# A change to a kernel

A Trainium2 kernel in raw Bass. Each change is traced through the code before it is run; then its result is given, and at the end why.

## The inputs

From the reference program:

~~~python
kernel_name = 'mk_macaron_d1_jaxref_r8_6e2d94'
~~~

The reference program's inputs, by name, type and shape:

~~~text
L0_attn_x: float32 [1, 2048, 128]
L0_attn_norm1_w: float32 [128]
L0_attn_norm1_b: float32 [128]
L0_attn_norm2_w: float32 [128]
L0_attn_norm2_b: float32 [128]
L0_attn_wq: float32 [128, 128]
L0_attn_wk: float32 [128, 128]
L0_attn_wv: float32 [128, 128]
L0_attn_wo: float32 [128, 128]
L0_attn_w1: float32 [512, 128]
L0_attn_b1: float32 [512]
L0_attn_w2: float32 [128, 512]
L0_attn_b2: float32 [128]
L0_attn_ls1: float32 [128]
L0_attn_ls2: float32 [128]
L0_ffn_Wr: float32 [128, 8]
L0_ffn_Wu: float32 [7, 128, 512]
L0_ffn_Wg: float32 [7, 128, 512]
L0_ffn_Wd: float32 [7, 512, 128]
L0_ffn_Wu_s: float32 [128, 512]
L0_ffn_Wg_s: float32 [128, 512]
L0_ffn_Wd_s: float32 [512, 128]
~~~

## The kernel

This version passes the check below. Parts that the changes do not touch are left out, as marked.

~~~python
import numpy as np
import concourse.bass as bass
from concourse import mybir
from contextlib import ExitStack
fp32 = mybir.dt.float32
bf16 = mybir.dt.bfloat16
u32 = mybir.dt.uint32
i32 = mybir.dt.int32
ALU = mybir.AluOpType
ACT = mybir.ActivationFunctionType
AX = mybir.AxisListType
P = 128
D = 128
SEQ = 2048
NT = SEQ // P
CH = 4
NCH = NT // CH
HID = 512
HC = HID // P
NE = 8
NX = NE - 1
NS = (SEQ + NX * (P - 1)) // P
PAST = NS * P
EPS = 1e-5
HEADS = 16
HD = D // HEADS
WINDOW = 125
NEG = -1e30
class Chain:
    def __init__(self, eng, sem):
        self.eng, self.sem, self.n = eng, sem, 0
    def mark(self, ins):
        self.n += 1
        ins.then_inc(self.sem, 1)
        return self.n
    def link(self, ins):
        self.eng.wait_ge(self.sem, self.mark(ins))
class Consts:
    IDENT = 0
    BEFORE = IDENT + P
    IOTA8 = BEFORE + P
    KTILE = IOTA8 + NE
    ITILE = KTILE + NT
    HALF = ITILE + NS * (NX - 1)
    WIDTH = HALF + NT
def const_tables():
    c = np.zeros((P, Consts.WIDTH), np.float32)
    r = np.arange(P)
    c[:, Consts.IDENT:Consts.IDENT + P] = np.eye(P)
    c[:, Consts.BEFORE:Consts.BEFORE + P] = r[:, None] < r[None, :]
    c[:, Consts.IOTA8:Consts.IOTA8 + NE] = np.arange(NE) - NE
    c[:, Consts.KTILE:Consts.KTILE + NT] = np.arange(NT) * P
    c[:, Consts.ITILE:Consts.HALF] = np.repeat(np.arange(NS), NX - 1)
    c[:, Consts.HALF:] = -0.5
    inv = (1.0 / np.float32(10000.0) ** (np.arange(0, HD, 2, dtype=np.float32) / HD)).astype(np.float32)
    ang = np.outer(np.arange(SEQ, dtype=np.float32), inv).astype(np.float32)
    ang = np.concatenate([ang, ang], axis=1)
    sign = np.where(np.arange(HD) < HD // 2, -1.0, 1.0)
    cos = np.repeat(np.cos(ang).T, HEADS, axis=0).astype(np.float32)
    sin = np.repeat((np.sin(ang) * sign).T, HEADS, axis=0).astype(np.float32)
    q, k = np.arange(P)[:, None], np.arange(2 * P)[None, :] - P
    ok = (q - k >= 0) & (q - k < WINDOW)
    mask = np.where(ok, 0.0, NEG).astype(np.float32)
    masks = np.concatenate([mask, mask[:, :P].T, mask[:, P:].T], axis=1)
    return c, cos, sin, masks
class SharedExpert:
    def __init__(self, nc, ctx, tag, W, hT, x_sb, lo, hi, pU, pG, pY, sg):
        def sem(name):
            return ctx.enter_context(nc.semaphore(f"{tag}_shared_{name}"))
        self.W, self.hT, self.x_sb, self.pU, self.pG, self.pY, self.sg = W, hT, x_sb, pU, pG, pY, sg
        self.lo, self.n, self.steps = lo, hi - lo, (hi - lo) * HC
        self.bufs = min(2, hi - lo)
        self.aT = ctx.enter_context(nc.sbuf_tensor(f"{tag}_shared_aT", [P, self.bufs * HC, 512], fp32))
        self.up_done = sem("up_done")
        self.silu_done = sem("silu_done")
        self.a_ready = sem("a_ready")
        self.down_done = sem("down_done")
        self.added = sem("added")
    def rows(self, c):
        return slice(512 * (self.lo + c), 512 * (self.lo + c) + 512)
    def pe_up(self, pe, k):
        c, j = divmod(k, HC)
        if k >= 2:
            pe.wait_ge(self.a_ready, k - 1)
        pe.matmul(self.pG[k % 2], self.W.Wgs[:, P * j:P * j + P], self.hT[:, self.rows(c)], start=True, stop=True)
        pe.matmul(self.pU[k % 2], self.W.Wus[:, P * j:P * j + P], self.hT[:, self.rows(c)], start=True,
                  stop=True).then_inc(self.up_done, 1)
    def pe_down(self, pe, c):
        pe.wait_ge(self.a_ready, HC * c + HC)
        if c >= 1:
            pe.wait_ge(self.added, c)
        b = HC * (c % self.bufs)
        for t in range(CH):
            for j in range(HC):
                last = pe.matmul(self.pY[:, P * t:P * t + P], self.aT[:, b + j, P * t:P * t + P], self.W.Wds[:, j, :],
                                 start=j == 0, stop=j == HC - 1)
        last.then_inc(self.down_done, 1)
    def act_silu(self, act, k):
        act.wait_ge(self.up_done, k + 1)
        if k >= 2:
            act.wait_ge(self.a_ready, k - 1)
        act.activation(self.sg[:, k % 2, :], self.pG[k % 2], ACT.Silu).then_inc(self.silu_done, 1)
    def dve_mult(self, dve, k):
        c, j = divmod(k, HC)
        dve.wait_ge(self.silu_done, k + 1)
        if c >= self.bufs:
            dve.wait_ge(self.down_done, c - self.bufs + 1)
        dve.tensor_tensor(self.aT[:, HC * (c % self.bufs) + j, :], self.pU[k % 2], self.sg[:, k % 2, :], ALU.mult
                          ).then_inc(self.a_ready, 1)
    def dve_add(self, dve, c):
        dve.wait_ge(self.down_done, c + 1)
        x = self.x_sb[:, CH * (self.lo + c):CH * (self.lo + c) + CH, :]
        dve.scalar_tensor_tensor(x, self.pY.rearrange("p (t d) -> p t d", d=D), 0.5, x, ALU.mult, ALU.add
                                 ).then_inc(self.added, 1)
FRONT = 2
FRONT_STEPS = HC * FRONT + 2
BACK = NCH - 1
GATHERED_AHEAD = 1
def gather_results(pool, C, z, gathered, g):
    for t in range(CH * g, CH * g + CH):
        pool.indirect_dma_start(z[:, t, :], None, C.ys_dram,
                                bass.IndirectOffsetOnAxis(C.get_at[:, t:t + 1], 0)).then_inc(gathered[g], 16)
def moe(nc, C, W, x_sb, z, tag, x_in, x_out):
    first = x_in is not None
    NORM_FROM = 0 if first else NCH - 1
    ctx = ExitStack()
    with ctx:
        def sb(name, shape, dt=fp32):
            return ctx.enter_context(nc.sbuf_tensor(f"{tag}_{name}", shape, dt))
        def sem(name):
            return ctx.enter_context(nc.semaphore(f"{tag}_{name}"))
        bank = [ctx.enter_context(nc.psum_tensor(f"{tag}_bank{k}", [P, 512], fp32)) for k in range(8)]
        pX = bank[0]
        pR = bank[1]
        pU, pG = bank[2:4], bank[4:6]
        pAT = bank[6]
        pY = [bank[7], bank[1]]
        stats = sb("stats", [P, NT, 6])
        mv = sb("mv", [P, NT, 2])
        rstd = sb("rstd", [P, NT])
        h = C.h
        hT = C.hT
        lg = sb("lg", [P, NT, NE])
        top = sb("top", [P, NT])
        ex = sb("ex", [P, NT, NE])
        prob, get_at = C.prob, C.get_at
        onehot = sb("onehot", [P, NT + 1, NE], bf16)
        cnt = sb("cnt", [P, NE, NT])
        tiles = sb("tiles", [P, NE])
        ends = sb("ends", [P, NE])
        base = sb("base", [P, NE])
        ones8 = sb("ones8", [P, NE])
        slot = sb("slot", [P, NT])
        put_at = sb("put_at", [P, NT], u32)
        past = sb("past", [1, NS, NX - 1])
        eidf = sb("eidf", [1, NS])
        eid = sb("eid", [1, NS], i32)
        sg = sb("sg", [P, 2, HID])
        xs = sb("xs", [P, NS, D])
        xsT = sb("xsT", [P, 2, P])
        a = sb("a", [P, 2, HID])
        eT = sb("eT", [P, 2, HC, P])
        ys = sb("ys", [P, 4, D])
        shared = SharedExpert(nc, ctx, tag, W, hT, x_sb, 0, BACK if first else NCH, [b[:, :] for b in pU], [b[:, :] for b in pG],
                              pY[0][:, :], sg)
        s_x = [sem(f"x_loaded{g}") for g in range(NCH)]
        s_v = sem("dve_chain")
        s_vareps = sem("var_ready")
        s_rstd = sem("rstd_ready")
        s_h = sem("h_ready")
        s_tr = sem("h_transposed")
        s_hT = sem("hT_ready")
        s_lg = sem("logits_done")
        s_ex_in = sem("exp_input")
        s_ex = sem("exp_done")
        s_oh = sem("onehot_ready")
        s_rank = sem("ranks_done")
        s_put_at = sem("put_at_ready")
        s_eid = sem("eid_ready")
        s_scat = sem("rows_scattered")
        s_xs = [sem(f"sorted_loaded{k}") for k in range(4)]
        e_tr = sem("sorted_transposed")
        e_xsT = sem("xsT_ready")
        e_up = sem("expert_up_done")
        e_silu = sem("expert_silu_done")
        e_a = sem("expert_a_ready")
        e_at = sem("expert_a_transposed")
        e_eT = sem("eT_ready")
        e_dn = sem("expert_down_done")
        e_y = sem("expert_y_ready")
        s_ys = [sem(f"y_stored{k}") for k in range(4)]
        gathered = C.gathered[tag]
        combined = sem("combined")
        s_out = sem("out_stored")
        load_parts = [(0, 2), (2, 6), (6, 14), (14, NS)]
        hs_rows = C.hs_dram.rearrange("(t p) d -> p t d", p=P)
        ys_rows = C.ys_dram.rearrange("(t p) d -> p t d", p=P)
        block = ctx.enter_context(nc.Block())
        @block.sync
        def _(sp):
            if first:
                for g in range(NCH):
                    sp.dma_start(x_sb[:, CH * g:CH * g + CH, :],
                                 x_in.rearrange("(t p) d -> p t d", p=P)[:, CH * g:CH * g + CH, :]
                                 ).then_inc(s_x[g], 16)
                C.load_moe_weights(sp)
                C.load_block_weights(sp)
            sp.wait_ge(s_scat, 16 * NT)
            for k, (lo, hi) in enumerate(load_parts):
                sp.dma_start(xs[:, lo:hi, :], hs_rows[:, lo:hi, :]).then_inc(s_xs[k], 16)
            for i in range(NS):
                sp.wait_ge(e_y, i + 1)
                sp.dma_start(ys_rows[:, i, :], ys[:, i % 4, :]).then_inc(s_ys[i % 4], 16)
            if not first:
                out_rows = x_out.rearrange("(t p) d -> p t d", p=P)
                for g in range(NCH):
                    sp.wait_ge(combined, CH * (g + 1))
                    sp.dma_start(out_rows[:, CH * g:CH * g + CH, :], x_sb[:, CH * g:CH * g + CH, :]
                                 ).then_inc(s_out, 16)
                sp.wait_ge(s_out, 16 * NCH)
        @block.gpsimd
        def _(pool):
            pool.wait_ge(C.s_const, 16)
            for g in range(NORM_FROM, NCH):
                pool.wait_ge(s_vareps, g - NORM_FROM + 1)
                pool.tensor_tensor(rstd[:, CH * g:CH * g + CH], mv[:, CH * g:CH * g + CH, 1],
                                   C.c[:, Consts.HALF:Consts.HALF + CH], ALU.pow).then_inc(s_rstd, 1)
            if first:
                pool.wait_ge(C.s_zeroed, 16 * 2)
            pool.wait_ge(s_put_at, 1)
            for t in range(NT):
                pool.indirect_dma_start(C.hs_dram, bass.IndirectOffsetOnAxis(put_at[:, t:t + 1], 0),
                                        h[:, t, :], None).then_inc(s_scat, 16)
            for k in range(4):
                pool.wait_ge(s_ys[k], 16 * len(range(k, NS, 4)))
            for g in range(GATHERED_AHEAD if first else NCH):
                gather_results(pool, C, z, gathered, g)
        @block.scalar
        def _(act):
            if first:
                C.load_consts(act)
            def evac_hT(n):
                g = NORM_FROM + n
                act.wait_ge(s_tr, n + 1)
                act.activation(hT[:, 512 * g:512 * g + 512], [pX, pAT][g % 2][:, :], ACT.Copy).then_inc(s_hT, 1)
            if first:
                evac_hT(0)
                evac_hT(1)
                shared.act_silu(act, 0)
                evac_hT(2)
                shared.act_silu(act, 1)
                evac_hT(3)
            else:
                shared.act_silu(act, 0)
                evac_hT(0)
                shared.act_silu(act, 1)
            act.wait_ge(s_ex_in, 1)
            act.activation(ex[:, :, :], lg[:, :, :], ACT.Exp).then_inc(s_ex, 1)
            for k in range(2, FRONT_STEPS):
                shared.act_silu(act, k)
            def evac_xsT(i):
                act.wait_ge(e_tr, i + 1)
                act.activation(xsT[:, i % 2, :], pX[:, 0:P], ACT.Copy).then_inc(e_xsT, 1)
            def store_y(i):
                act.wait_ge(e_dn, i + 1)
                if i >= 4:
                    act.wait_ge(s_ys[i % 4], 16 * (i // 4))
                act.activation(ys[:, i % 4, :], pY[i % 2][:, 0:P], ACT.Copy).then_inc(e_y, 1)
            evac_xsT(0)
            evac_xsT(1)
            for i in range(NS):
                act.wait_ge(e_up, i + 1)
                if i >= 2:
                    act.wait_ge(e_a, i - 1)
                else:
                    act.wait_ge(shared.a_ready, FRONT_STEPS)
                act.activation(sg[:, i % 2, :], pG[i % 2][:, :], ACT.Silu).then_inc(e_silu, 1)
                if i >= 2:
                    store_y(i - 2)
                if i + 2 < NS:
                    evac_xsT(i + 2)
            store_y(NS - 2)
            store_y(NS - 1)
            act.wait_ge(e_a, NS)
            for k in range(FRONT_STEPS, shared.steps):
                shared.act_silu(act, k)
        @block.vector
        def _(dve):
            ch = Chain(dve, s_v)
            if first:
                C.make_consts(nc, dve)
            dve.memset(ones8[:, :], 1.0)
            dve.memset(onehot[:, NT, :], 0.0)
            def statistics(g):
                if first:
                    dve.wait_ge(s_x[g], 16)
                for t in range(CH * g, CH * g + CH):
                    last = dve.bn_stats(stats[:, t, :], x_sb[:, t, :])
                ch.link(last)
                for t in range(CH * g, CH * g + CH):
                    last = dve.bn_aggr(mv[:, t, :], stats[:, t, :])
                ch.link(last)
                dve.tensor_scalar(mv[:, CH * g:CH * g + CH, 1], mv[:, CH * g:CH * g + CH, 1], EPS, None,
                                  ALU.add).then_inc(s_vareps, 1)
            def normalize(g):
                dve.wait_ge(s_rstd, g - NORM_FROM + 1)
                for t in range(CH * g, CH * g + CH):
                    dve.tensor_scalar(h[:, t, :], x_sb[:, t, :], mv[:, t, 0:1], rstd[:, t:t + 1],
                                      ALU.subtract, ALU.mult).then_inc(s_h, 1)
            statistics(NORM_FROM)
            for g in range(NORM_FROM, NCH):
                if g + 1 < NCH:
                    statistics(g + 1)
                normalize(g)
            plog = pR[:, 0:NT * NE].rearrange("p (t e) -> p t e", e=NE)
            dve.wait_ge(s_lg, 1)
            ch.link(dve.tensor_reduce(top[:, :], plog, AX.X, ALU.max))
            dve.tensor_tensor(lg[:, :, :], plog, top[:, :].unsqueeze(2).to_broadcast([P, NT, NE]),
                              ALU.subtract).then_inc(s_ex_in, 1)
            dve.wait_ge(s_ex_in, 1)
            ch.link(dve.tensor_scalar(cnt[:, :, :].rearrange("p e t -> p (e t)"),
                                      lg[:, :, :].rearrange("p t e -> p (t e)"), 0.0, -float(NE),
                                      ALU.is_ge, ALU.mult))
            cand = cnt[:, :, :].rearrange("p e t -> p (e t)").rearrange("p (t e) -> p t e", e=NE)
            iota = C.c[:, Consts.IOTA8:Consts.IOTA8 + NE].unsqueeze(1).to_broadcast([P, NT, NE])
            ch.link(dve.tensor_tensor(cand, cand, iota, ALU.add))
            ch.link(dve.tensor_reduce(top[:, :], cand, AX.X, ALU.min))
            ch.link(dve.tensor_scalar(top[:, :], top[:, :], float(NE), None, ALU.add))
            dve.tensor_tensor(onehot[:, 0:NT, :], iota, top[:, :].unsqueeze(2).to_broadcast([P, NT, NE]),
                              ALU.is_equal).then_inc(s_oh, 1)
            dve.wait_ge(s_ex, 1)
            ch.link(dve.tensor_reduce(prob[:, :], ex[:, :, :], AX.X, ALU.add))
            ch.link(dve.reciprocal(prob[:, :], prob[:, :]))
            shared.dve_mult(dve, 0)
            shared.dve_mult(dve, 1)
            ranks = pR[:, 256:256 + (NT + 1) * NE].rearrange("p (t e) -> p t e", e=NE)
            dve.wait_ge(s_rank, 1)
            ch.link(dve.tensor_copy(tiles[:, :], ranks[:, NT, :]))
            ch.link(dve.tensor_tensor(cnt[:, :, :], tiles[:, :].unsqueeze(2).to_broadcast([P, NE, NT]),
                                      C.c[:, Consts.KTILE:Consts.KTILE + NT].unsqueeze(1).to_broadcast([P, NE, NT]),
                                      ALU.is_gt))
            ch.link(dve.tensor_reduce(tiles[:, :], cnt[:, :, :], AX.X, ALU.add))
            ch.link(dve.tensor_tensor_scan(ends[:, :], ones8[:, :], tiles[:, :], 0.0, ALU.mult, ALU.add))
            ch.link(dve.tensor_tensor(base[:, :], ends[:, :], tiles[:, :], ALU.subtract))
            ch.link(dve.tensor_scalar(base[:, :], base[:, :], float(P), None, ALU.mult))
            ch.link(dve.memset(base[:, NX:NE], float(PAST)))
            ch.link(dve.tensor_tensor(ex[:, :, :], ranks[:, 0:NT, :],
                                      base[:, :].unsqueeze(1).to_broadcast([P, NT, NE]), ALU.add))
            ch.link(dve.tensor_tensor(ex[:, :, :], ex[:, :, :], onehot[:, 0:NT, :], ALU.mult))
            ch.link(dve.tensor_reduce(slot[:, :], ex[:, :, :], AX.X, ALU.add))
            dve.tensor_copy(put_at[:, :], slot[:, :]).then_inc(s_put_at, 1)
            ch.link(dve.tensor_scalar(get_at[:, :], slot[:, :], float(PAST), None, ALU.min))
            ch.link(dve.tensor_tensor(past[:, :, :],
                                      C.c[0:1, Consts.ITILE:Consts.HALF].rearrange("p (i e) -> p i e", e=NX - 1),
                                      ends[0:1, 0:NX - 1].unsqueeze(1).to_broadcast([1, NS, NX - 1]), ALU.is_ge))
            ch.link(dve.tensor_reduce(eidf[:, :], past[:, :, :], AX.X, ALU.add))
            dve.tensor_copy(eid[:, :], eidf[:, :]).then_inc(s_eid, 1)
            for k in range(2, FRONT_STEPS):
                shared.dve_mult(dve, k)
                if k % HC == 2 and k > HC:
                    shared.dve_add(dve, k // HC - 1)
            shared.dve_add(dve, FRONT - 1)
            def evac_eT(i):
                dve.wait_ge(e_at, i + 1)
                dve.tensor_copy(eT[:, i % 2, :, :], pAT[:, :].rearrange("p (c r) -> p c r", r=P)).then_inc(e_eT, 1)
            for i in range(NS):
                if i >= 2:
                    evac_eT(i - 2)
                dve.wait_ge(e_silu, i + 1)
                dve.tensor_tensor(a[:, i % 2, :], pU[i % 2][:, :], sg[:, i % 2, :], ALU.mult).then_inc(e_a, 1)
            evac_eT(NS - 2)
            evac_eT(NS - 1)
            def combine(g):
                dve.wait_ge(gathered[g], 16 * CH)
                dve.wait_ge(shared.added, g + 1)
                for t in range(CH * g, CH * g + CH):
                    dve.scalar_tensor_tensor(x_sb[:, t, :], z[:, t, :], prob[:, t:t + 1], x_sb[:, t, :],
                                             ALU.mult, ALU.add).then_inc(combined, 1)
            for k in range(FRONT_STEPS, shared.steps):
                shared.dve_mult(dve, k)
                if not first and k == HC * NCH - 1:
                    combine(0)
                if k % HC == 2 and k > HC * (FRONT + 1):
                    shared.dve_add(dve, k // HC - 1)
            if not first:
                combine(1)
                combine(2)
            shared.dve_add(dve, shared.n - 1)
            if not first:
                combine(3)
        @block.tensor
        def _(pe):
            ident = C.c[:, Consts.IDENT:Consts.IDENT + P]
            if first:
                pe.wait_ge(C.s_const, 16)
                pe.wait_ge(C.s_bits, 3)
            def turn(n):
                g = NORM_FROM + n
                pe.wait_ge(s_h, CH * n + CH)
                if n >= 2:
                    pe.wait_ge(s_hT, n - 1)
                for j in range(CH):
                    last = pe.transpose([pX, pAT][g % 2][:, P * j:P * j + P], h[:, CH * g + j, :], ident)
                last.then_inc(s_tr, 1)
            def logits(g):
                if g >= NORM_FROM:
                    pe.wait_ge(s_hT, g - NORM_FROM + 1)
                for t in range(CH * g, CH * g + CH):
                    last = pe.matmul(pR[:, NE * t:NE * t + NE], hT[:, P * t:P * t + P], W.Wr[:, :],
                                     start=True, stop=True)
                if g == NCH - 1:
                    last.then_inc(s_lg, 1)
            if first:
                turn(0)
                turn(1)
                pe.wait_ge(C.s_w[0], 16)
                logits(0)
                pe.wait_ge(C.s_w[1], 16 * 3)
                shared.pe_up(pe, 0)
                turn(2)
                logits(1)
                shared.pe_up(pe, 1)
                turn(3)
                logits(2)
            else:
                shared.pe_up(pe, 0)
                for g in range(NCH - 1):
                    logits(g)
                turn(0)
                shared.pe_up(pe, 1)
            logits(NCH - 1)
            def rank():
                pe.wait_ge(s_oh, 1)
                R = pR[:, 256:256 + (NT + 1) * NE]
                pe.matmul(R, C.before[:, :], onehot[:, :, :].rearrange("p t e -> p (t e)"), start=True, stop=False)
                for s in range(NT):
                    last = pe.matmul(R[:, NE * (s + 1):].rearrange("p (t e) -> p t e", e=NE), C.ones[:, :],
                                     onehot[:, s, :].unsqueeze(1).to_broadcast([P, NT - s, NE]),
                                     start=False, stop=s == NT - 1)
                last.then_inc(s_rank, 1)
            rank()
            for k in range(2, FRONT_STEPS):
                shared.pe_up(pe, k)
                if k % HC == 1:
                    shared.pe_down(pe, k // HC - 1)
            def expert_transpose(i):
                for k, (lo, hi) in enumerate(load_parts):
                    if i == lo:
                        pe.wait_ge(s_xs[k], 16)
                if i >= 1:
                    pe.wait_ge(e_xsT, i)
                pe.transpose(pX[:, 0:P], xs[:, i, :], ident).then_inc(e_tr, 1)
            expert = []
            def load_experts():
                regs = [pe.alloc_register(f"{tag}_expert{i}") for i in range(NS)]
                pe.load(regs, eid[0:1, 0:NS])
                expert.extend(pe.snap(x, donate=True, min_val=0, max_val=NX - 1) for x in regs)
            def expert_up(i):
                e = expert[i]
                pe.wait_ge(e_xsT, i + 1)
                if i >= 2:
                    pe.wait_ge(e_a, i - 1)
                else:
                    pe.wait_ge(shared.a_ready, FRONT_STEPS - 1 + i)
                pe.matmul(pG[i % 2][:, :], xsT[:, i % 2, :], W.Wg[:, bass.ds(e * HID, HID)], start=True, stop=True)
                pe.matmul(pU[i % 2][:, :], xsT[:, i % 2, :], W.Wu[:, bass.ds(e * HID, HID)], start=True,
                          stop=True).then_inc(e_up, 1)
            def expert_aT(i):
                pe.wait_ge(e_a, i + 1)
                if i >= 1:
                    pe.wait_ge(e_eT, i)
                for c in range(HC):
                    last = pe.transpose(pAT[:, P * c:P * c + P], a[:, i % 2, P * c:P * c + P], ident)
                last.then_inc(e_at, 1)
            def expert_down(i):
                e = expert[i]
                pe.wait_ge(e_eT, i + 1)
                if i >= 2:
                    pe.wait_ge(e_y, i - 1)
                for c in range(HC):
                    last = pe.matmul(pY[i % 2][:, 0:P], eT[:, i % 2, c, :], W.Wd[:, bass.ds(e * HID + c * P, P)],
                                     start=c == 0, stop=c == HC - 1)
                last.then_inc(e_dn, 1)
            pe.wait_ge(s_eid, 1)
            load_experts()
            pe.wait_ge(shared.added, FRONT)
            if first:
                pe.wait_ge(C.s_w[2], 16 * 3)
            expert_transpose(0)
            expert_transpose(1)
            expert_up(0)
            for i in range(NS):
                if i + 1 < NS:
                    expert_up(i + 1)
                if i + 2 < NS:
                    expert_transpose(i + 2)
                expert_aT(i)
                if i >= 1:
                    expert_down(i - 1)
            expert_down(NS - 1)
            for k in range(FRONT_STEPS, shared.steps):
                shared.pe_up(pe, k)
                if k % HC == 1:
                    pe.wait_ge(e_y, NS)
                    shared.pe_down(pe, k // HC - 1)
            pe.wait_ge(e_y, NS)
            shared.pe_down(pe, shared.n - 1)
def layer_norm(dve, ch, src, stats, mv, dst, s_var, s_rstd, rstd, lo, hi, nth, s_done=None):
    for t in range(lo, hi):
        last = dve.bn_stats(stats[:, t, :], src[:, t, :])
    ch.link(last)
    for t in range(lo, hi):
        last = dve.bn_aggr(mv[:, t, :], stats[:, t, :])
    ch.link(last)
    dve.tensor_scalar(mv[:, lo:hi, 1], mv[:, lo:hi, 1], EPS, None, ALU.add).then_inc(s_var, 1)
    dve.wait_ge(s_rstd, nth + 1)
    for t in range(lo, hi):
# ... lines 518 to 523 left out
SH = 2
SPT = HEADS // SH
NK = NT * SPT
LAG = 16
VALUES_AFTER = 2
MAX_AT, V_AT = 10.5, 16.0
OUT_AT = (-1, 2, 3)
NORM2_AT = (5.0, 7.0, 9.5)
NORM_AT = (-14, -10, -7)
TURN_AT = (0, 0.2, 2.5, 2.5)
PROJ_AT = ((6, 7, 14, 15), (1.5, 2.5, 7, 8), (6, 7, 14, 15), (6, 7, 14, 15))
SPLIT_AT = ((9.2, 17.2, 0), (4.7, 10.2, 0), (9.2, 17.2, 0), (9.2, 17.2, 0))
MROW = HD * 6
Q_PARTS = (0, 0, 1, 1, 0, 2)
K_PARTS = (0, 1, 0, 1, 2, 0)
def attention_timeline():
# ... lines 540 to 544 left out
    for t in range(NT):
# ... lines 546 to 551 left out
        for s in range(3):
            ev.append((done + OUT_AT[s], 3, ("out", t, s)))
        if t % CH == CH - 1 and t < NT - 1:
            c = t // CH
            for s in range(2):
                ev.append((done + NORM2_AT[s], 3, ("norm", c, 3 + s)))
            ev.append((done + NORM2_AT[2], 3, ("turn2", c)))
    for c in range(NCH):
        base = SPT * CH * (c - 1)
        for s in range(3):
            ev.append((base + (NORM_AT[s] if c else s - 3), 3, ("norm", c, s)))
        ev.append((base + TURN_AT[c], 3, ("turn", c)))
        for s, at in enumerate(PROJ_AT[c]):
            ev.append((base + at, 3, ("proj", c, s)))
        for which in range(2):
# ... lines 567 to 570 left out
            free = base + LAG + 1 + SPT * which
            ev.append((max(ready, free) if c else base + 27 - 0.1 * which, 3, ("stack", c, which)))
    ev.sort(key=lambda e: e[:2])
    return [e[2] for e in ev]
def attention(nc, A, C, W, x_sb, z):
    ctx = ExitStack()
    with ctx:
        def sb(name, shape, dt=fp32):
            return ctx.enter_context(nc.sbuf_tensor(f"att_{name}", shape, dt))
        def sem(name):
            return ctx.enter_context(nc.semaphore(f"att_{name}"))
        pS = [ctx.enter_context(nc.psum_tensor(f"att_scores{k}", [P, SH, 2 * P], fp32)) for k in range(3)]
        pT = [ctx.enter_context(nc.psum_tensor(f"att_turned{k}", [P, SH, 2, P], fp32)) for k in range(3)]
        pO = ctx.enter_context(nc.psum_tensor("att_out", [P, 512], fp32))
        pM = ctx.enter_context(nc.psum_tensor("att_jobs", [P, 512], fp32))
        def flat_bank(p):
            return p[:, :, :].rearrange("p i k -> p (i k)") if len(p.shape) == 3 else \
                p[:, :, :, :].rearrange("p i s k -> p (i s k)")
        sg = sb("shared_sg", [P, 2, HID])
        shared = SharedExpert(nc, ctx, "att", W, C.hT, x_sb, BACK, NCH, [flat_bank(pS[0]), flat_bank(pS[1])],
                              [flat_bank(pT[0]), flat_bank(pT[1])], flat_bank(pS[2]), sg)
        proj_bank = {("proj", 0, 1): flat_bank(pT[2]), ("proj", 0, 2): pO[:, :]}
# ... lines 593 to 638 left out
        splits = {e: n for n, e in enumerate(e for e in timeline if e[0] == "split")}
        first = timeline.index(("scores", 0))
        early, main = timeline[:first], timeline[first:]
        STACKED = 16 * len(Q_PARTS)
        def split_part(eng, ch, c, which, i):
# ... lines 644 to 658 left out
        def walk(events, does):
            for e in events:
                if e[0] in does:
                    does[e[0]](*e[1:])
        block = ctx.enter_context(nc.Block())
        @block.sync
        def _(sp):
            def load_rotary(c):
                for k, name in enumerate(("cos_table", "sin_table")):
                    sp.dma_start(rot[:, c % 2, k, :], A[name][:, 512 * c:512 * c + 512]).then_inc(s_rot[c % 2], 16)
            stack_fill = A["stack_fill"].bitcast(bf16)
            def fill(k):
                zero = stack_fill[0:1, :].rearrange("a (h n) -> a h n", n=512)
                ones = stack_fill[1:2, :].rearrange("a (h n) -> a h n", n=512)
                rest = P - MROW - 3
                sp.dma_start(qs[MROW:P, k, :, :], zero.to_broadcast([P - MROW, HEADS, 512])).then_inc(s_fill[k], 16)
                sp.dma_start(ks[MROW:MROW + 3, :, k, :], ones.to_broadcast([3, HEADS, 512])).then_inc(s_fill[k], 16)
                sp.dma_start(ks[MROW + 3:P, :, k, :], zero.to_broadcast([rest, HEADS, 512])).then_inc(s_fill[k], 16)
            def stack(c, which):
                sp.wait_ge(s_split[which], c + 1)
                if c >= 2 and which == 0:
                    sp.wait_ge(s_T, SPT * CH * (c - 1))
                    zero = stack_fill[0:1, :].rearrange("a (h n) -> a h n", n=512)
                    sp.dma_start(qs[MROW:MROW + 3, c % 2, :, :], zero.to_broadcast([3, HEADS, 512])
                                 ).then_inc(s_fill[c % 2], 16)
                if c >= 2 and which == 1:
                    sp.wait_ge(s_T, SPT * (CH * (c - 1) + 1))
                to = qs[:, c % 2, :, :] if which == 0 else ks[:, :, c % 2, :]
                for m, k in enumerate((Q_PARTS, K_PARTS)[which]):
                    sp.dma_start(to[HD * m:HD * m + HD, :, :], split[which][:, k, :]).then_inc(s_stack[which], 16)
                if which == (c > 0) and c + 2 < NCH:
                    load_rotary(c + 2)
            def max_rows(t):
                c, j = divmod(t, CH)
                sp.wait_ge(s_free, job[("max_turn", t)] + 1)
                for k in range(3):
                    sp.dma_start(qs[MROW + k:MROW + k + 1, c % 2, :, P * j:P * j + P],
                                 mrows[HEADS * k:HEADS * k + HEADS, t % 2, :]).then_inc(s_mr[t % 2], 16)
# ... lines 697 to 705 left out
            def norm(c, s):
                if s in (2, 4):
                    return
                norms[0] += 1
                pool.wait_ge(s_var, norms[0])
                pool.tensor_tensor(rstd[:, CH * c:CH * c + CH], mv[:, CH * c:CH * c + CH, 1],
                                   C.c[:, Consts.HALF:Consts.HALF + CH], ALU.pow).then_inc(s_rstd, 1)
            def do_split(c, which, i):
                if (c, which) != (0, 1):
                    split_part(pool, ch, c, which, i)
            def max_split(t):
                pool.wait_ge(s_max, HEADS * (t + 1))
                m, (p1, p2, p3) = mx[:, t % 4, :], (mparts[:, t % 2, HEADS * k:HEADS * k + HEADS] for k in range(3))
                ch.link(pool.tensor_copy(p1, m))
                ch.link(pool.tensor_tensor(mrest[:, :], m, p1, ALU.subtract))
                ch.link(pool.tensor_copy(p2, mrest[:, :]))
                pool.tensor_tensor(p3, mrest[:, :], p2, ALU.subtract).then_inc(s_ms, 1)
# ... lines 723 to 730 left out
        def _(act):
            def turn(c):
                act.wait_ge(s_full, job[("turn", c)] + 1)
                act.activation(hT[:, 512 * c:512 * c + 512], pM[:, :], ACT.Identity,
                               scale=W.n1w[:, 0:1], bias=W.n1b[:, 0:1]).then_inc(s_free, 1)
            def v(t):
                act.wait_ge(s_full, job[("v", t)] + 1)
                if t >= 3:
                    act.wait_ge(s_PV, SPT * (t - 1))
                act.activation(va[:, t % 3, :, 0:HD], pM[:, 0:P].rearrange("p (h d) -> p h d", d=HD),
                               ACT.Copy).then_inc(s_free, 1)
            def max_turn(t):
                act.wait_ge(s_full, job[("max_turn", t)] + 1)
                if t >= 2:
                    act.wait_ge(s_mr[t % 2], 48 * (t // 2))
                act.activation(mrows[:, t % 2, :], pM[:, 0:P // 2].bitcast(bf16)[0:3 * HEADS, :], ACT.Copy
                               ).then_inc(s_free, 1)
            def out(t, s):
                if s == 0:
                    act.wait_ge(s_PV, SPT * (t + 1))
                    if t >= 1:
                        act.wait_ge(s_full, job[("out", t - 1, 0)] + 1)
                    act.activation(oT[:, :, :], pO[:, :].rearrange("p (s q) -> p s q", q=P), ACT.Copy
                                   ).then_inc(s_oe, 1)
                if s == 1:
                    act.wait_ge(s_full, job[("out", t, 1)] + 1)
                    act.activation(oo[:, :], pM[:, 0:P], ACT.Copy).then_inc(s_free, 1)
            def turned(k):
                act.wait_ge(s_T, k + 1)
                if k >= 4:
                    act.wait_ge(s_PV, k - 3)
                if k < SPT:
                    src, dst = pT[k % 3][:, :, 1, :], pt[:, k % 4, :, 1, :]
                else:
                    src, dst = pT[k % 3][:, :, :, :], pt[:, k % 4, :, :, :]
                act.activation(dst, src, ACT.Exp).then_inc(s_exp, 1)
            def turn2(c):
                act.wait_ge(s_full, job[("turn2", c)] + 1)
                act.activation(hT[:, 512 * c:512 * c + 512], pM[:, :], ACT.Identity,
                               scale=W.n2w[:, 0:1], bias=W.n2b[:, 0:1]).then_inc(s_free, 1)
            for k in range(HC):
                shared.act_silu(act, k)
            walk(early, {"turn": turn})
            act.wait_ge(s_va, 1)
# ... lines 775 to 777 left out
        def _(dve):
            ch = Chain(dve, s_v)
            norms = [0]
            def norm(c, s):
# ... lines 782 to 790 left out
                if s in (1, 2, 4):
                    dve.wait_ge(s_rstd, norms[0])
                    for t in range(lo, hi):
                        src, dst = (x_sb[:, t, :], z[:, t, :]) if s == 1 else (z[:, t, :], h[:, t, :])
                        last = dve.tensor_scalar(dst, src, mv[:, t, 0:1], rstd[:, t:t + 1],
                                                 ALU.subtract, ALU.mult)
# ... lines 797 to 800 left out
                if s == 3:
                    dve.wait_ge(s_free, job[("out", c * CH + CH - 1, 2)] + 1)
                src = x_sb if s == 0 else z
                for t in range(lo, hi):
                    last = dve.bn_stats(stats[:, t, :], src[:, t, :])
# ... lines 806 to 811 left out
            def proj(c, s):
                dve.wait_ge(s_full, job[("proj", c, s)] + 1)
                dve.wait_ge(s_rot[c % 2], 32 * (c // 2 + 1))
                if c >= 1:
                    dve.wait_ge(s_split[s // 2], c)
                src = proj_bank.get(("proj", c, s), pM[:, :])
                dve.scalar_tensor_tensor(part[:, s // 2, s % 2, :], src, HD ** -0.5 if s < 2 else 1.0,
                                         rot[:, c % 2, s % 2, :], ALU.mult, ALU.mult).then_inc(s_rope, 1)
                dve.wait_ge(s_rope, 4 * c + s + 1)
                dve.sem_inc(s_free, 1)
# ... lines 822 to 834 left out
            def scores(k):
                t = k // SPT
                dve.wait_ge(s_S, k + 1)
                for i in range(SH):
                    n = SH * k + i
                    head = n % HEADS
                    if n >= 4:
                        dve.wait_ge(s_max, n - 3)
                    if t >= 4 and head == 0:
                        dve.wait_ge(s_ms, t - 3)
                    keys = slice(0, 2 * P) if t else slice(P, 2 * P)
                    dve.tensor_tensor_reduce(junk[:, n % 4, keys], pS[k % 3][:, i, keys],
                                             C.masks32[:, keys], 1.0, -3e38, ALU.add, ALU.max,
                                             mx[:, t % 4, head:head + 1]).then_inc(s_max, 1)
            def do_split(c, which, i):
                if (c, which) == (0, 1):
                    split_part(dve, ch, c, which, i)
# ... lines 852 to 854 left out
            ch.link(dve.tensor_tensor(W.woT[:, :], W.woT[:, :], W.ls1[:, :], ALU.mult))
            shared.dve_mult(dve, 0)
            shared.dve_mult(dve, 1)
            norm(0, 0)
            shared.dve_mult(dve, 2)
            norm(0, 1)
            shared.dve_mult(dve, 3)
            norm(0, 2)
            rest = early[early.index(("norm", 0, 2)) + 1:]
# ... lines 864 to 870 left out
        def _(pe):
            ident = C.c[:, Consts.IDENT:Consts.IDENT + P]
            nth_norm = {}
            for e in timeline:
                if e[0] == "norm" and e[2] in (2, 4):
                    nth_norm[e[1], e[2]] = len(nth_norm) + 1
            def start(e):
                if e in proj_bank:
                    return
                if e == ("proj", 0, 3):
                    pe.wait_ge(s_free, job[("proj", 0, 0)] + 1)
                elif job[e] >= 1:
                    pe.wait_ge(s_free, job[e])
            def turn(c):
                start(("turn", c))
                pe.wait_ge(s_h, nth_norm[c, 2])
                for j in range(CH):
                    last = pe.transpose(pM[:, P * j:P * j + P], h[:, CH * c + j, :], ident)
                last.then_inc(s_full, 1)
            def turn2(c):
                start(("turn2", c))
                pe.wait_ge(s_h, nth_norm[c, 4])
                for j in range(CH):
                    last = pe.transpose(pM[:, P * j:P * j + P], h[:, CH * c + j, :], ident)
                last.then_inc(s_full, 1)
            def proj(c, s):
                start(("proj", c, s))
                pe.matmul(proj_bank.get(("proj", c, s), pM[:, :]), (W.wqT, W.wqrT, W.wkT, W.wkrT)[s][:, :], hT[:, 512 * c:512 * c + 512],
                          start=True, stop=True).then_inc(s_full, 1)
            def v(t):
                start(("v", t))
                pe.matmul(pM[:, 0:P], hT[:, P * t:P * t + P], W.wvT[:, :], start=True, stop=True
                          ).then_inc(s_full, 1)
            def max_turn(t):
                start(("max_turn", t))
                pe.wait_ge(s_ms, t + 1)
                pe.transpose(pM[:, 0:P // 2].bitcast(bf16)[0:3 * HEADS, :], mparts[:, t % 2, :], C.identb[:, :]
                             ).then_inc(s_full, 1)
            def out(t, s):
                start(("out", t, s))
                if s == 0:
                    pe.wait_ge(s_oe, t + 1)
                    for j in range(HEADS // 4):
                        last = pe.transpose(pM[:, P * j:P * j + P], oT[:, j, :], ident)
                    last.then_inc(s_full, 1)
                if s == 1:
                    pe.transpose(pM[:, 0:P], o[:, :], ident).then_inc(s_full, 1)
                if s == 2:
                    pe.matmul(pM[:, 0:P], oo[:, :], W.woT[:, :], start=True, stop=True).then_inc(s_full, 1)
            def key_tile(t):
                return slice(P * (t % (2 * CH)), P * (t % (2 * CH)) + P)
            def scores(k):
# ... lines 923 to 930 left out
                for i in range(SH):
# ... lines 932 to 935 left out
                    if t % (2 * CH):
                        last = pe.matmul(dst, q, keys[:, key_tile(t - 1).start:key_tile(t).stop], start=True, stop=True)
                    else:
                        if t:
                            pe.matmul(dst[:, 0:P], q, keys[:, key_tile(t - 1)], start=True, stop=True)
                        last = pe.matmul(dst[:, P:], q, keys[:, key_tile(t)], start=True, stop=True)
                last.then_inc(s_S, 1)
            def turned(k):
# ... lines 944 to 947 left out
                if k >= 3:
                    pe.wait_ge(s_exp, k - 2)
                sides = (0, 1) if t else (1,)
                dst = pT[k % 3]
                mask = C.masksT[:, :].rearrange("p (s q) -> p s q", q=P)[:, sides[0]:, :]
                pe.matmul(dst[:, :, sides[0]:, :], C.identb[:, :],
                          mask.unsqueeze(1).to_broadcast([P, SH, len(sides), P]), start=True, stop=False)
                for i in range(SH):
                    head = (SH * k + i) % HEADS
                    keys = ks[:, head, :, :].rearrange("p c n -> p (c n)")
                    for s in sides:
                        last = pe.matmul(dst[:, i, s, :], keys[:, key_tile(t - 1 + s)],
                                         qs[:, c % 2, head, P * j:P * j + P], start=False,
                                         stop=i == SH - 1 and s == 1)
                last.then_inc(s_T, 1)
            def values(k):
                t = k // SPT
                if k == 0:
                    pe.wait_ge(s_free, job[("v", 0)] + 1)
                if k % SPT == 0 and t >= 1:
                    pe.wait_ge(s_free, job[("v", t)] + 1)
                    pe.wait_ge(s_oe, t)
# ... lines 970 to 980 left out
            for k in range(HC):
                shared.pe_up(pe, k)
            pe.wait_ge(C.s_w2, 16 * C.N_W2)
            projected = early.index(("proj", 0, 3)) + 1
# ... lines 985 to 989 left out
def ffn(nc, C, W, x_sb, z):
    ctx = ExitStack()
    with ctx:
        def sb(name, shape, dt=fp32):
            return ctx.enter_context(nc.sbuf_tensor(f"ffn_{name}", shape, dt))
        def sem(name):
            return ctx.enter_context(nc.semaphore(f"ffn_{name}"))
        bank = [ctx.enter_context(nc.psum_tensor(f"ffn_bank{k}", [P, 512], fp32)) for k in range(8)]
# ... lines 998 to 1009 left out
        s_hT = sem("hT_ready")
        s_w = sem("w2_scaled")
        s_xz = sem("residual_ready")
        s_up = sem("up_done")
# ... lines 1014 to 1016 left out
        NK = NCH * HC
        norms = [NCH - 1] + list(range(NCH - 1))
        block = ctx.enter_context(nc.Block())
        @block.gpsimd
        def _(pool):
            ch = Chain(pool, s_p)
            def pow(n):
                lo = CH * norms[n]
                pool.wait_ge(s_var, n + 1)
                pool.tensor_tensor(rstd[:, lo:lo + CH], mv[:, lo:lo + CH, 1],
                                   C.c[:, Consts.HALF:Consts.HALF + CH], ALU.pow).then_inc(s_rstd, 1)
            def residual(g):
                xg = x_sb[:, CH * g:CH * g + CH, :]
                ch.link(pool.tensor_tensor(xg, xg, z[:, CH * g:CH * g + CH, :], ALU.add))
                pool.tensor_tensor(xg, xg, W.b2[:, :].unsqueeze(1).to_broadcast([P, CH, D]), ALU.add).then_inc(s_xz, 1)
# ... lines 1032 to 1041 left out
        def _(dve):
            ch = Chain(dve, s_v)
            def norm(n, src):
                layer_norm(dve, ch, src, stats, mv, h, s_var, s_rstd, rstd, CH * norms[n], CH * norms[n] + CH, n, s_h)
            norm(0, z)
            dve.tensor_tensor(W.w2T[:, :, :], W.w2T[:, :, :], W.ls2[:, :].unsqueeze(1).to_broadcast([P, HC, D]),
                              ALU.mult).then_inc(s_w, 1)
            for g in range(NCH):
                dve.wait_ge(s_dn, g + 1)
                dve.wait_ge(s_xz, g + 1)
                xg = x_sb[:, CH * g:CH * g + CH, :]
                dve.tensor_tensor(xg, pY[g % 2][:, :].rearrange("p (t d) -> p t d", d=D), xg, ALU.add).then_inc(s_add, 1)
                if g < NCH - 1:
                    dve.wait_ge(s_add, g + 1)
                    norm(g + 1, x_sb)
        @block.scalar
        def _(act):
            def turned(n):
                g = norms[n]
                act.wait_ge(s_tr, n + 1)
                if n == 0:
                    act.activation(hT[:, 512 * g:512 * g + 512], pT[n % 2][:, :], ACT.Identity,
                                   scale=W.n2w[:, 0:1], bias=W.n2b[:, 0:1]).then_inc(s_hT, 1)
                else:
                    act.activation(hT[:, 512 * g:512 * g + 512], pT[n % 2][:, :], ACT.Copy).then_inc(s_hT, 1)
            for k in range(NK):
# ... lines 1068 to 1072 left out
                if k == HC + 1:
                    turned(0)
                if g >= 2 and c == HC - 1:
                    turned(g - 1)
            turned(NCH - 1)
        @block.tensor
        def _(pe):
            ident = C.c[:, Consts.IDENT:Consts.IDENT + P]
            def turn(n):
                pe.wait_ge(s_h, CH * n + CH)
                if n >= 2:
                    pe.wait_ge(s_hT, n - 1)
                for j in range(CH):
                    last = pe.transpose(pT[n % 2][:, P * j:P * j + P], h[:, CH * norms[n] + j, :], ident)
                last.then_inc(s_tr, 1)
            def down(g):
                pe.wait_ge(s_g, HC * g + HC)
                if g == 0:
                    pe.wait_ge(s_w, 1)
                if g >= 2:
                    pe.wait_ge(s_add, g - 1)
                for j in range(CH):
                    for c in range(HC):
                        last = pe.matmul(pY[g % 2][:, P * j:P * j + P], fT[:, g % 2, c, P * j:P * j + P],
                                         W.w2T[:, c, :], start=c == 0, stop=c == HC - 1)
                last.then_inc(s_dn, 1)
            for g in range(NCH):
                if g == NCH - 1:
                    pe.wait_ge(s_hT, 1)
                for c in range(HC):
                    if g >= 1:
                        pe.wait_ge(s_g, HC * (g - 1) + c + 1)
                    pe.matmul(pF[c][:, :], W.w1T[:, P * c:P * c + P], hT[:, 512 * g:512 * g + 512],
                              start=True, stop=True).then_inc(s_up, 1)
                    if g == 1 and c == 1:
                        turn(0)
                if g >= 2:
                    turn(g - 1)
                if g >= 1:
                    down(g - 1)
            down(NCH - 1)
            turn(NCH - 1)
def store(nc, x_sb, x_out):
    with nc.semaphore("stored") as s_out, nc.Block() as block:
        @block.sync
        def _(sp):
            sp.dma_start(x_out.rearrange("(t p) d -> p t d", p=P), x_sb[:, :, :]).then_inc(s_out, 16)
            sp.wait_ge(s_out, 16)
class Shared:
    pass
def program(nc, A, out, upto="x3"):
    ctx = ExitStack()
    with ctx:
        def sb(name, shape, dt=fp32):
            return ctx.enter_context(nc.sbuf_tensor(name, shape, dt))
        def sem(name):
            return ctx.enter_context(nc.semaphore(name))
        C, W = Shared(), Shared()
        C.hs_dram = nc.dram_tensor("sorted_rows", [PAST + SEQ, D], fp32).ap()
        C.ys_dram = nc.dram_tensor("sorted_results", [PAST + P, D], fp32).ap()
        C.c = sb("consts", [P, Consts.WIDTH])
        C.before = sb("before", [P, P], bf16)
        C.ones = sb("ones", [P, P], bf16)
        C.s_const = sem("consts_loaded")
        C.s_w = [sem(f"{k}_weights_loaded") for k in ("router", "shared", "expert")]
        C.s_zero = sem("zeros_written")
        C.s_zeroed = sem("scratch_zeroed")
        C.s_bits = sem("bf16_consts_ready")
        x_sb = sb("x_rows", [P, NT, D])
        C.h = sb("h_rows", [P, NT, D])
        C.gathered = {tag: [sem(f"{tag}_gathered{g}") for g in range(NCH)] for tag in ("m1", "m2")}
        C.hT = sb("moe_hT", [P, SEQ])
        C.prob = sb("prob", [P, NT])
        C.get_at = sb("get_at", [P, NT], u32)
# ... lines 1147 to 1153 left out
        def load_consts(eng):
            eng.dma_start(C.c[:, :], A["const_table"]).then_inc(C.s_const, 16)
            eng.dma_start(C.masks32[:, :], A["mask_table"]).then_inc(C.s_mask, 16)
        def load_moe_weights(eng):
# ... lines 1158 to 1166 left out
            ):
                eng.dma_start(dst, src).then_inc(C.s_w[kind], 16)
            eng.wait_ge(C.s_zero, 1)
            for dst, n in ((C.hs_dram[0:PAST, :], NS), (C.ys_dram[PAST:PAST + P, :], 1)):
# ... lines 1171 to 1173 left out
            def row(name):
                return A[name].rearrange("(a n) -> a n", a=1).to_broadcast([P, D])
            def column(name):
                return A[name].rearrange("(p a) -> p a", a=1)
# ... lines 1178 to 1187 left out
        def make_consts(nc, dve):
            dve.memset(C.zeros[:, :, :], 0.0).then_inc(C.s_zero, 1)
            dve.wait_ge(C.s_const, 16)
            dve.tensor_copy(C.before[:, :], C.c[:, Consts.BEFORE:Consts.BEFORE + P]).then_inc(C.s_bits, 1)
            dve.memset(C.ones[:, :], 1.0).then_inc(C.s_bits, 1)
            dve.tensor_copy(C.identb[:, :], C.c[:, Consts.IDENT:Consts.IDENT + P])
            dve.wait_ge(C.s_mask, 16)
            dve.tensor_copy(C.masksT[:, :], C.masks32[:, 2 * P:4 * P]).then_inc(C.s_bits, 1)
        C.zeros = sb("zeros", [P, 1, D])
        C.s_mask = sem("masks_loaded")
        C.s_w2 = sem("block_weights_loaded")
        C.masks32 = sb("masks32", [P, 4 * P])
        C.masksT = sb("masksT", [P, 2 * P], bf16)
        C.identb = sb("identb", [P, P], bf16)
# ... lines 1202 to 1208 left out
        C.N_W2 = 16
        z = sb("z_rows", [P, NT, D])
        C.load_consts, C.load_moe_weights, C.load_block_weights, C.make_consts = (
            load_consts, load_moe_weights, load_block_weights, make_consts)
# ... lines 1213 to 1221 left out
_INS = ["L0_attn_x", "L0_attn_norm1_w", "L0_attn_norm1_b", "L0_attn_norm2_w", "L0_attn_norm2_b",
# ... lines 1223 to 1238 left out
def kernel(**inputs):
    import concourse.bacc as bacc
    from concourse.bass_utils import run_bass_kernel_spmd
    nc = bacc.Bacc("TRN2", target_bir_lowering=False, num_devices=1)
    arrays = inputs_for_launch(inputs)
    args = {n: nc.dram_tensor(n, a.shape, mybir.dt.from_np(a.dtype), kind="ExternalInput").ap()
            for n, a in arrays.items()}
    out = nc.dram_tensor("out", (1, SEQ, D), fp32, kind="ExternalOutput").ap()
    program(nc, args, out)
    r = run_bass_kernel_spmd(nc, [arrays], core_ids=[0])
    return r.results[0]["out"]
~~~

## The check

Each version is built for the chip and then run in the instruction-level simulator with its race detector on. The run must end, and the outputs must be finite and agree with the reference within bounds. A version can fail by a data race, a semaphore race, a deadlock, NaN or inf, wrong values, a read of memory that it has not written, or a refusal by the build. The simulator fills memory that was never written with NaN and refuses most reads of bytes that still belong to an earlier tile. The race detector takes semaphore waits and drains, with what follows from them, as order. Queue order serves between TensorE's matmuls and transposes, except in the row-tile case below; on another engine it does not order a compute instruction's write after an earlier compute instruction's read, whatever the distance. It also counts as data races, when nothing orders them, two engines on one PSUM bank and 32-partition quadrant, reads included; two matmuls from different row tiles of one tiling mode into one bank and quadrant; and two Pool instructions in which different Q7 cores both read or both write the same 16 partitions, the cores being counted from each operand's start partition. A wait on an engine's compute instruction covers its earlier compute instructions. Most reads of SBUF or PSUM bytes last written under another tensor's name are refused, padding included.

## Change 1, to the kernel above

~~~diff
--- before.py
+++ after.py
@@ -113,7 +113,7 @@
         dve.scalar_tensor_tensor(x, self.pY.rearrange("p (t d) -> p t d", d=D), 0.5, x, ALU.mult, ALU.add
                                  ).then_inc(self.added, 1)
 FRONT = 2
-FRONT_STEPS = HC * FRONT + 2
+FRONT_STEPS = HC * FRONT + 3
 BACK = NCH - 1
 GATHERED_AHEAD = 1
 def gather_results(pool, C, z, gathered, g):
@@ -243,20 +243,11 @@
                 g = NORM_FROM + n
                 act.wait_ge(s_tr, n + 1)
                 act.activation(hT[:, 512 * g:512 * g + 512], [pX, pAT][g % 2][:, :], ACT.Copy).then_inc(s_hT, 1)
-            if first:
-                evac_hT(0)
-                evac_hT(1)
-                shared.act_silu(act, 0)
-                evac_hT(2)
-                shared.act_silu(act, 1)
-                evac_hT(3)
-            else:
-                shared.act_silu(act, 0)
-                evac_hT(0)
-                shared.act_silu(act, 1)
+            for n in range(NCH - NORM_FROM):
+                evac_hT(n)
             act.wait_ge(s_ex_in, 1)
             act.activation(ex[:, :, :], lg[:, :, :], ACT.Exp).then_inc(s_ex, 1)
-            for k in range(2, FRONT_STEPS):
+            for k in range(FRONT_STEPS):
                 shared.act_silu(act, k)
             def evac_xsT(i):
                 act.wait_ge(e_tr, i + 1)
@@ -332,7 +323,6 @@
             ch.link(dve.tensor_reduce(prob[:, :], ex[:, :, :], AX.X, ALU.add))
             ch.link(dve.reciprocal(prob[:, :], prob[:, :]))
             shared.dve_mult(dve, 0)
-            shared.dve_mult(dve, 1)
             ranks = pR[:, 256:256 + (NT + 1) * NE].rearrange("p (t e) -> p t e", e=NE)
             dve.wait_ge(s_rank, 1)
             ch.link(dve.tensor_copy(tiles[:, :], ranks[:, NT, :]))
@@ -355,7 +345,7 @@
                                       ends[0:1, 0:NX - 1].unsqueeze(1).to_broadcast([1, NS, NX - 1]), ALU.is_ge))
             ch.link(dve.tensor_reduce(eidf[:, :], past[:, :, :], AX.X, ALU.add))
             dve.tensor_copy(eid[:, :], eidf[:, :]).then_inc(s_eid, 1)
-            for k in range(2, FRONT_STEPS):
+            for k in range(1, FRONT_STEPS):
                 shared.dve_mult(dve, k)
                 if k % HC == 2 and k > HC:
                     shared.dve_add(dve, k // HC - 1)
@@ -415,20 +405,18 @@
                 turn(1)
                 pe.wait_ge(C.s_w[0], 16)
                 logits(0)
-                pe.wait_ge(C.s_w[1], 16 * 3)
-                shared.pe_up(pe, 0)
                 turn(2)
                 logits(1)
-                shared.pe_up(pe, 1)
                 turn(3)
-                logits(2)
             else:
-                shared.pe_up(pe, 0)
-                for g in range(NCH - 1):
-                    logits(g)
+                logits(0)
+                logits(1)
                 turn(0)
-                shared.pe_up(pe, 1)
-            logits(NCH - 1)
+            logits(2)
+            logits(3)
+            if first:
+                pe.wait_ge(C.s_w[1], 16 * 3)
+            shared.pe_up(pe, 0)
             def rank():
                 pe.wait_ge(s_oh, 1)
                 R = pR[:, 256:256 + (NT + 1) * NE]
@@ -439,7 +427,7 @@
                                      start=False, stop=s == NT - 1)
                 last.then_inc(s_rank, 1)
             rank()
-            for k in range(2, FRONT_STEPS):
+            for k in range(1, FRONT_STEPS):
                 shared.pe_up(pe, k)
                 if k % HC == 1:
                     shared.pe_down(pe, k // HC - 1)
~~~

### Trace

1. The hunks in order.
 - `FRONT_STEPS = HC * FRONT + 3`: 11 instead of 10. It is read by the ACT, DVE and PE loops of `moe` and by the `a_ready` waits of the first experts.
 - ACT: `evac_hT` for all n, then Exp, then `act_silu` for k = 0..10. Touches `hT`, `sg`, banks 0, 6, 4, 5, `s_hT`, `silu_done`.
 - DVE: `dve_mult(dve, 1)` before the rank wait is removed.
 - DVE: the front loop becomes `range(1, FRONT_STEPS)`. Touches `aT`, `a_ready`, and `x_sb` and `added` through `dve_add`.
 - PE: transposes and logits are regrouped; the one early `pe_up(0)` comes after all the logits, and the `s_w[1]` wait moves with it.
 - PE: the front loop becomes k = 1..10.

2. Could the new PE order block on the logits? In m1 (`first`), `turn(0)`, `turn(1)`, `logits(0)`, `turn(2)`, `logits(1)`, `turn(3)`, `logits(2)`, `logits(3)` run. `turn(2)` needs `s_hT` 1 and `turn(3)` needs 2; ACT evacuates 0, 1, 2, 3 without any silu between. In m2, `NORM_FROM` is 3: `logits(0)`, `logits(1)`, `turn(0)` into pAT, `logits(2)`, and `logits(3)` waiting for `s_hT` 1. The final increment of `s_lg` still comes from g = 3. Nothing blocks here.

3. Is a weight or hT row read early? The `pe.wait_ge(C.s_w[1], 16 * 3)` stands directly before `shared.pe_up(pe, 0)` in m1. `rows(0)` was evacuated under `s_hT` 1, and `logits(3)` has waited for 4. Closed by those waits.

4. Can Exp and silu deadlock with rank? DVE posts `s_ex_in` after `s_lg`; ACT does Exp, then silu(0) on `up_done` 1. PE issued `pe_up(0)` before `rank()`. DVE posts `s_oh`, waits for `s_ex`, then `dve_mult(0)` on `silu_done` 1, then waits for `s_rank`. PE's rank needs only `s_oh`. Every wait has an earlier producer.

5. Front loop by hand. PE k = 1 needs nothing; k = 2 needs `a_ready` 1 from `dve_mult(0)`. DVE does mult(1) after `s_eid`. At k = 5 PE issues up(5), then `pe_down(0)` on `a_ready` 4. At k = 9 it issues up(9), then `pe_down(1)` on `a_ready` 8 and `added` 1; DVE's add(0) follows mult(6), so `added` 1 arrives. At k = 10, up(10) waits for `a_ready` 9; mult(8) waits for `down_done` 1, which is posted. The loop ends on all three engines with `a_ready` 11. No cycle.

6. Bank parity: before, the last steps 8 and 9 used sides 0 and 1, and `expert_up(i)` waited for `FRONT_STEPS - 1 + i`, that is 9 and 10. Now the last steps are 9 (side 1) and 10 (side 0), and expert 0 on side 0 waits for `a_ready` 10, which covers mult(9) only. Does `expert_up(0)` overwrite pU[0], pG[0] while step 10 reads them? PE first executes `pe.wait_ge(shared.added, FRONT)`, value 2. Which instruction posts the second `added` has to be established.

7. DVE's loop has `if k % HC == 2 and k > HC: shared.dve_add(dve, k // HC - 1)`. For k = 1..10, k = 2 fails `k > 4`; k = 6 gives add(0); k = 10 is new and gives 10 // 4 - 1 = 1, add(1). So `added` 2 comes after mult(10) on the same engine, and a wait on it covers mult(10), which itself waited for `silu_done` 11. The side-0 hazard of step 6 closes through this.

8. The next printed line after the loop is `shared.dve_add(dve, FRONT - 1)`, again add(1). Before the change, the loop ended at k = 9 and this was the only add(1). Now add(1) runs twice: `added` goes 1, 2, 3, and x for chunk 1 (tiles 4..7) receives 0.5 * pY twice.

9. Is the second add ordered after the first? Its only wait is `dve.wait_ge(self.down_done, c + 1)`, value 2, already met by the first. `dve_add` posts `added` but DVE does not wait for it between the two. Both read and write `x_sb[:, 4:8, :]`. The Trainium skill's Vector engine page says the DRAIN does not make a same-engine read-after-write safe, and that AWS's compiler treats such a pair as needing a semaphore. Nothing between the two adds supplies one, so the second reads and rewrites x without order after the first's write. This is met in m1, on every schedule.

10. Does the second add also race with PE on bank 7? `expert_down(0)` writes pY[0] after `e_eT` 1, posted by `evac_eT(0)` later on DVE, so it covers the second add. That one closes.

11. Tail counts. NS = (2048 + 7 * 127) // 128 = 22. In m1, `shared.steps` is 12, so the tail is k = 11 on side 1. `expert_down(21)` waited for `e_eT` 22, so the expert banks are free, and ACT has `e_a` 22 before reusing `sg`. No add occurs in the m1 loop; add(2) follows. In m2 the tail is k = 11..15; `pe_down(2)` at k = 13 and add(2) after mult(14) keep their places. However `added` runs one ahead, so `pe_down(3)`, waiting for `added` 3, no longer waits for add(2) by that semaphore: PE may rewrite bank 7 while DVE reads it. `combine(2)` similarly waits for 3 and can read chunk 2 of x behind add(2) without cover.

12. Ranking. Certain and first: two unordered in-place adds on `x_sb` chunk 1 in m1. The doubled shared-expert term would also give wrong values, but only at the final comparison; the detector meets the race earlier. The bank 7 overlap in m2 is later and of the same class. No new operand is illegal and no deadlock appears. The forecast is a failure by a data race on `x_sb`, with wrong values as the second possibility.

Verdict before the run: it fails with a data race (chance of passing: 2 in 100).

### Result

The version read memory that it had not written, or went out of bounds.

~~~text
RuntimeError: Attempt to read data for sbuf tensor m1_shared_aT (id: 65) accessed memory that's uninitialized
~~~

## Trying a fix

The message names `m1_shared_aT`, read before written. In `moe`, PE's front loop now starts at k = 1, and its test `if k % HC == 1` holds there, so it calls `pe_down(pe, -1)`. That waits for `a_ready` 0, which always passes, takes b = 4 * (-1 % 2) = 4 and reads `aT` slices 4..7; `dve_mult` writes them only for k = 4..7. The changed line `range(1, FRONT_STEPS)` set it off: k = 1 used to be outside the loop. The repair must start the downs at k = 5; a bound on the test keeps the new order. The other end has the sibling slip of step 8: k = 10 now performs add(1), and the line after DVE's loop repeats it, so that line must go.

~~~diff
--- before.py
+++ after.py
@@ -350,5 +350,4 @@
                 if k % HC == 2 and k > HC:
                     shared.dve_add(dve, k // HC - 1)
-            shared.dve_add(dve, FRONT - 1)
             def evac_eT(i):
                 dve.wait_ge(e_at, i + 1)
@@ -430,5 +429,5 @@
             for k in range(1, FRONT_STEPS):
                 shared.pe_up(pe, k)
-                if k % HC == 1:
+                if k % HC == 1 and k > HC:
                     shared.pe_down(pe, k // HC - 1)
             def expert_transpose(i):
~~~

PE now calls only down(0) at k = 5 and down(1) at k = 9, so `down_done` reaches 2. DVE adds at k = 6 and k = 10, so `added` reaches 2 after mult(10), which also frees bank side 0 for `expert_up(0)`. The tails then count as before: add(2) posts 3 and, in m2, add(3) posts 4. The remaining risk is an ordering lost with the moved silus or something in a left-out line; neither shows in the printed waits. Chance of passing: 90 in 100.

The patched version passed the check.

The run confirms the patched version, with both hunks together; it was not run on a chip. The bound on PE's test cures the stray read and adds no wait. Deleting the trailing `dve_add` leaves one add per chunk, but no run tested that hunk alone, so the need for it rests on the code. All 11 front steps and the regrouped order stay, so nothing of the change is given up, and no other printed place needs mending.

## Why change 1 failed

The rule, from the check, is that for most reads bytes must be written before they are read. In the original kernel `range(2, FRONT_STEPS)` protected the test: its first hit was k = 5.

A chip would be harmed too, by the code (not run): the extra `down_done` makes m1's final `dve_add(2)`, waiting for 3, satisfied by calls -1, 0 and 1, before `pe_down(2)`, so it can add bank 7's expert result into `x_sb`.

The trace in hindsight. Step 5 went wrong. It says "k = 1 needs nothing" and names k = 5 as the first `pe_down`, without evaluating `if k % HC == 1:` at the new first trip. Step 7 did that arithmetic for DVE's guard, where `k > HC` exists, but not for PE's.

Step 11 misses that call -1 puts `down_done` one ahead, so that in m1 add(2) no longer waits for `pe_down(2)`, and in m2 add(3), waiting for 4, no longer waits for `pe_down(3)`. The bank 7 overlap in m2 that step 11 claims and step 12 repeats is false: `pe_down(3)` also waits for `a_ready` 16, posted by mult(15), which follows add(2) on DVE, so that wait covers add(2). Step 12 calls the race of step 9 the first fault, but the stray read comes earlier on PE.

The duplicate `dve_add(1)` of steps 7 and 8 is a real second fault by the code (not run alone): 0.5 * pY added twice to chunk 1. The patched version lacks it, because the add after DVE's loop is deleted and k = 10 performs the only add(1). Whether the detector would report the pair in step 9 is not run.

To carry over. When a loop's first index is lowered, evaluate every unchanged modulo guard in its body at the new first trip, and carry a negative argument through the callee's wait value and slot index. When its last index is raised, do the same at the new last trip, and check whether a call after the loop repeats what the new trip does.
